# A change to a kernel

A Trainium2 kernel in raw Bass. Each change is traced through the code before it is run; then its result is given, and at the end why.

## The inputs

From the reference program:

~~~python
kernel_name = 'mk_xattn_ffn_d4_seqx_r8_65de11'
~~~

The reference program's inputs, by name, type and shape:

~~~text
x: float32 [2, 256, 512]
ctx_4096: float32 [2, 512, 512]
mask_1x1xSxS2_ff0: float32 [1, 1, 256, 512]
L0_xattn_x1_scale: float32 [1]
L0_xattn_x1_zp: float32 [1]
L0_xattn_x2_scale: float32 [1]
L0_xattn_x2_zp: float32 [1]
L0_ffn_qweight: int32 [8, 512, 16]
L0_ffn_lut4: float32 [512, 16]
L0_ffn_lut8: float32 [512, 256]
L0_ffn_bias: float32 [512]
L1_xattn_Wq_d: float32 [512, 64]
L1_xattn_W_qk: float32 [64, 512]
L1_xattn_Wkv_d: float32 [512, 32]
L1_xattn_Wv_u: float32 [32, 512]
L1_ffn_w_gate: float32 [1376, 512]
L1_ffn_w_up: float32 [1376, 512]
L1_ffn_w_down: float32 [512, 1376]
L1_ffn_s_gate: float32 [1]
L1_ffn_s_up: float32 [1]
L1_ffn_s_down: float32 [1]
L2_xattn_q_proj_w: float32 [4096, 512]
L2_xattn_k_proj_w: float32 [1024, 512]
L2_xattn_v_proj_w: float32 [1024, 512]
L2_xattn_o_proj_w: float32 [512, 4096]
L2_xattn_q_norm_w: float32 [128]
L2_xattn_k_norm_w: float32 [128]
L2_ffn_router_weight: float32 [64, 512]
L2_ffn_router_bias: float32 [64]
L2_ffn_expert_bias: float32 [64, 512]
L3_xattn_conv_w: float32 [1, 2, 7]
L3_xattn_bn_gamma: float32 [1]
L3_xattn_bn_beta: float32 [1]
L3_ffn_Wb: float32 [512, 512]
L3_ffn_bias: float32 [512]
L3_ffn_Wr: float32 [8, 512]
L3_ffn_A: float32 [8, 16, 512]
L3_ffn_Bm: float32 [8, 512, 16]
~~~

## The kernel

This version passes the check below. Parts that the changes do not touch are left out, as marked.

~~~python
from contextlib import ExitStack
import numpy as np
import concourse.bass as bass
from concourse import mybir
F32, BF16, I32, U16, F32R = mybir.dt.float32, mybir.dt.bfloat16, mybir.dt.int32, mybir.dt.uint16, mybir.dt.float32r
ALU = mybir.AluOpType
ACT = mybir.ActivationFunctionType
AX = mybir.AxisListType
P = 128
B, SEQ, D = 2, 256, 512
CTX = 512
TILES = B * SEQ // P
TPB = SEQ // P
KT = D // P
CTILES = B * CTX // P
CPB = CTX // P
EPS = 1e-5
ROUND = 1.5 * 2.0 ** 23
BANKS = 8
class Own:
    def __init__(self, engine, semaphore):
        self.engine, self.semaphore, self.count = engine, semaphore, 0
# ... lines 23 to 25 left out
    def wait(self):
        self.engine.wait_ge(self.semaphore, self.count)
class Core:
    def __init__(self, nc, stack):
        self.nc, self.stack, self.norms, self.turned, self.label = nc, stack, 0, 0, ""
# ... lines 31 to 33 left out
        self.xn = sb("xn", [P, TILES, D], F32)
        self.xnT = sb("xnT", [P, KT, TILES * P], F32)
        self.ctxT = sb("ctxT", [P, KT, B * CTX], F32)
        self.ident = sb("ident", [P, P], F32)
        self.ident16 = sb("ident16", [P, P], BF16)
# ... lines 39 to 47 left out
        self.bank = [stack.enter_context(nc.psum_tensor(f"bank{i}", [P, 512], F32)) for i in range(BANKS)]
# ... lines 49 to 62 left out
        self.tile_xn = self.keep("tile_xn")
# ... lines 64 to 66 left out
    def sbuf(self, name, shape, dtype, stack=None, side="left"):
        return (stack or self.stack).enter_context(self.nc.sbuf_tensor(self.label + name, shape, dtype, side=side))
    def sem(self, name):
        self.used.append(self.nc.alloc_semaphore(name=name))
        return self.used[-1]
# ... lines 72 to 77 left out
    def keep(self, name):
        return self.stack.enter_context(self.nc.semaphore(name))
def at(step, per, c):
    i, offset = step
    return per * offset + c if i is None else i * (2 * per) + (per * offset + c)
def after(step, steps=1):
# ... lines 84 to 87 left out
    def __init__(self, engine, semaphore, i, per, base):
        self.engine, self.semaphore, self.i, self.per, self.base, self.count = engine, semaphore, i, per, base, 0
# ... lines 90 to 92 left out
    def wait(self):
        value = self.base + self.count
        self.engine.wait_ge(self.semaphore, value if self.i is None else self.i * self.per + value)
class StepOwn:
    def __init__(self, engine, semaphore, step, per):
        self.engine, self.semaphore, self.step, self.per, self.count = engine, semaphore, step, per, 0
# ... lines 99 to 101 left out
    def wait(self):
        self.engine.wait_ge(self.semaphore, at(self.step, self.per, self.count))
# ... lines 104 to 119 left out
        to, source = k.xn[:, t, :], k.x[:, t, :]
# ... lines 121 to 144 left out
    v, own = k.nc.vector, k.vown
# ... lines 146 to 188 left out
def tile_centred_scalar(k, m, summed, scratch):
    a = k.nc.scalar
    for t in range(TILES):
# ... lines 192 to 194 left out
        a.activation(scratch, k.x[:, t, :], ACT.Square, bias=k.negmean[:, t:t + 1],
                     accum_out=k.varep[:, t:t + 1]).then_inc(k.tile_variance, 1)
# ... lines 197 to 203 left out
def tile_variance_vector(k, t):
    v, own = k.nc.vector, k.vown
    own(v.bn_stats(k.stats[:, t, :], k.x[:, t, :]))
    own.wait()
    own(v.bn_aggr(k.meanvar[:, t, :], k.stats[:, t, :]))
    own.wait()
    v.tensor_scalar(k.varep[:, t:t + 1], k.meanvar[:, t, 1:2], EPS, None, ALU.add).then_inc(k.tile_variance, 1)
def tile_rows_vector(k, n, t):
    v = k.nc.vector
    v.wait_ge(k.tile_rstd, TILES * n + t + 1)
    v.tensor_scalar(k.xn[:, t, :], k.x[:, t, :], k.meanvar[:, t, 0:1], k.rstd[:, t:t + 1],
                    ALU.subtract, ALU.mult).then_inc(k.tile_xn, 1)
# ... lines 216 to 222 left out
INNER = 1376
IT1 = -(-INNER // P)
TAIL1 = INNER - (IT1 - 1) * P
PIECE = 3 * D
GATE, UP, DOWN = range(3)
class TernaryWeights:
    PIECES = [(GATE, f, P, INNER) for f in range(KT)] + [(UP, f, P, INNER) for f in range(KT)] + \
# ... lines 230 to 235 stand in the diff
        self.dram, self.scratch = dram, scratch
        self.total = small("total", [P, len(self.PIECES)], F32)
        self.sums = small("sums", [P, 3], F32)
        self.bound = small("bound", [P, 2, 3], F32)
        self.winv = small("winv", [P, 3], F32)
        self.wscale = small("wscale", [P, 3], F32)
        self.scales = small("scales", [P, 3], F32)
        self.raw = sb("raw", [P, 2, PIECE], F32)
        self.rounded = sb("rounded", [P, 2, PIECE], BF16)
        names = ("scales_loaded", "zeroed", "summed", "total_psum", "totals_taken", "bounds_ready", "rounded_ready")
        self.scales_loaded, self.zeroed, self.summed, self.total_psum, self.totals_taken, self.bounds_ready, \
# ... lines 247 to 260 stand in the diff
        target = target.rearrange("p (f c) -> p f c", c=D)
    sp.dma_start(target, source).then_inc(tw.loaded[n % 2], 16)
def ternary_sums_sync(k, first, end):
    tw, sp = k.ternary, k.nc.sync
# ... lines 265 to 271 stand in the diff
        sp.dma_start(tw.scales[:, i:i + 1], tw.dram["L1_ffn_" + name].unsqueeze(0).broadcast_to([P, 1]))\
          .then_inc(tw.scales_loaded, 16)
def ternary_sums_scalar(k, i):
    tw, a = k.ternary, k.nc.scalar
    _, _, rows, width = tw.PIECES[i]
    if i == 0:
        a.wait_ge(tw.zeroed, 1)
    a.wait_ge(tw.loaded[i % 2], 16 * (i // 2 + 1))
    raw = tw.raw[0:rows, i % 2, 0:width]
    a.activation(raw, raw, ACT.Abs, accum_out=tw.total[0:rows, i:i + 1]).then_inc(tw.summed, 1)
def ternary_sums_vector(k, i):
    tw, v = k.ternary, k.nc.vector
    _, _, rows, width = tw.PIECES[i]
# ... lines 285 to 289 left out
    tw, pe = k.ternary, k.nc.tensor
    pe.wait_ge(tw.summed, len(tw.PIECES))
    pe.matmul(bank[:, 0:len(tw.PIECES)], k.ones[:, :], tw.total[:, :], start=True, stop=True).then_inc(tw.total_psum, 1)
def ternary_bounds_vector(k, bank):
    tw, v = k.ternary, k.nc.vector
# ... lines 295 to 297 left out
        last = k.vown(v.tensor_reduce(tw.sums[:, w:w + 1], bank[:, tw.FIRST_OF[w]:tw.FIRST_OF[w + 1]], AX.X, ALU.add))
# ... lines 299 to 302 left out
    k.vown(v.tensor_scalar(tw.bound[:, 0, :], tw.sums[:, :], EPS, None, ALU.add))
    k.vown(v.tensor_tensor(tw.wscale[:, :], tw.sums[:, :], tw.scales[:, :], ALU.mult))
    k.vown.wait()
    k.vown(v.reciprocal(tw.winv[:, :], tw.bound[:, 0, :]))
# ... lines 307 to 347 stand in the diff
    k.norms += 2
    k.tile_norms += 1
# ... lines 350 to 356 left out
    CODES = 2 ** PLANES
    OT = D // P
    with ExitStack() as s:
# ... lines 360 to 388 left out
        S_ = {x: k.sem(f"l0_{x}") for x in names}
        WT, C, X, Y, KEYS = k.bank[0:2], k.bank[2:4], k.bank[2:4], k.bank[4:8], (k.bank[1], k.bank[3])
# ... lines 391 to 695 left out
HEADS1, LQ, LKV = 16, D // 8, D // 16
class ContextParts:
# ... lines 698 to 709 stand in the diff
        self.wq = sb("wq", [P, KT, 2 * LQ], F32)
        self.wkv = sb("wkv", [P, KT, P], F32)
        self.raw_v = sb("raw_v", [P, D], F32)
        self.raw_qk = sb("raw_qk", [P, HEADS1 * P], F32)
        self.wqk = sb("wqk", [P, 2, HEADS1 * P], F32R)
        self.wv = sb("wv", [P, D], F32R)
        self.keysT = sb("keysT", [P, B, CTX], F32R)
        self.qk_loaded, self.ctx_loaded, self.wq_loaded, self.wqk_high, self.wqk_low, self.wv_high, self.keys_psum, \
            self.keys_high = (k.keep("l1w_" + x) for x in ("qk_loaded", "ctx_loaded", "wq_loaded", "wqk_high", "wqk_low",
                                                           "wv_high", "keys_psum", "keys_high"))
def latent_loads(k, dram):
    lw, sp = k.latent, k.nc.sync
# ... lines 722 to 731 left out
def layer1_attention(k, dram):
    nc, n, m, lw = k.nc, k.tile_norms - 1, k.turned, k.latent
    k.turned += 1
    following = k.tile_norms
    k.tile_norms += 1
    HEADS, HD = HEADS1, D // HEADS1
    SCALE = LKV ** -0.5
    QUADS = HEADS // 4
    UNITS = TILES * HEADS
    PAIRS = B * HEADS // 2
    FIRST_PAIRS = 4
    COUNT_AT = range(40, 60, 5)
    NORM = range(3)
    MIXED_AT = {1: (0,), 2: (1,), 3: (2, 3)}
# ... lines 746 to 754 stand in the diff
        sums = k.sbuf("sums", [P, TILES, HEADS], F32, s)
        inverse = k.sbuf("inverse", [P, HEADS], F32, s)
        mixedT = k.sbuf("mixedT", [P, D], F32, s)
        mixed = k.sbuf("mixed", [P, D], F32, s)
# ... lines 759 to 763 left out
        S_ = {x: k.sem(f"l1a_{x}") for x in names}
        S, T, O, Q, X = k.bank[0:3], k.bank[3:5], k.bank[5], k.bank[6], k.bank[7]
        first = k.bank[0:2]
        value_bank = lambda r: k.bank[2] if r in (0, 2) else X
        latent_bank = lambda b: (Q, T[0])[b]
        pair_bank = lambda p: O if p < FIRST_PAIRS and p % 2 == 0 else Q
        pair_out = lambda p: (p // (HEADS // 2), slice(p % (HEADS // 2) * 2, p % (HEADS // 2) * 2 + 2))
        def pairs_at(u):
            if u < 8:
                return (FIRST_PAIRS + u // 2,) if u % 2 == 0 else ()
            p = HEADS // 2 + (u - 8) // 4
            return (p,) if u % 4 == 0 and p < PAIRS else ()
        with nc.Block(no_gpsimd_drain=True) as block:
# ... lines 777 to 788 stand in the diff
            def _(pe):
                def queries(p):
# ... lines 791 to 794 left out
                    b, heads = pair_out(p)
# ... lines 796 to 800 left out
                def value_rows(r):
                    if r >= CPB:
                        pe.wait_ge(S_["values_ready"], r)
                    elif r >= 2:
                        pe.wait_ge(S_["values_ready"], r - 1)
                    pe.matmul(value_bank(r)[:, :], keysT[:, r // CPB, (r % CPB) * P:(r % CPB + 1) * P], wv[:, :],
                              start=True, stop=True).then_inc(S_["values_psum"], 1)
                def scores(u):
                    if u >= 3:
                        pe.wait_ge(S_["probs_ready"], u - 2)
# ... lines 811 to 817 stand in the diff
                        pe.wait_ge(S_["probsT_ready"], u - 1)
                    pe.wait_ge(S_["probs_ready"], u + 1)
                    for c in range(CPB):
                        last = pe.transpose(T[u % 2][:, c * P:(c + 1) * P], probs[:, u % 4, c * P:(c + 1) * P],
                                            k.ident[:, :])
                    last.then_inc(S_["probsT_psum"], 1)
                def mix(quad, parts):
# ... lines 825 to 830 left out
                    for c in parts:
                        for i in range(4):
# ... lines 833 to 839 stand in the diff
                def turn_mixed(t):
                    if t >= 1:
# ... lines 842 to 847 left out
                    last.then_inc(S_["mixed_psum"], 1)
# ... lines 849 to 858 left out
                for b in range(B):
                    pe.wait_ge(k.xnT_ready, TILES * m + TPB * (b + 1))
                    rows = slice(b * SEQ, (b + 1) * SEQ)
# ... lines 862 to 875 left out
                for u in range(UNITS):
# ... lines 877 to 885 left out
                    if u % 2 == 1 and u < 2 * CPB:
                        value_rows(CPB + u // 2)
                    if u == 10:
                        pe.wait_ge(S_["values_ready"], B * CPB)
# ... lines 890 to 905 stand in the diff
                    v.wait_ge(S_["scores_psum"], u + 1)
                    v.tensor_reduce(negmax[:, tile(u), head(u):head(u) + 1], S[u % 3][:, :], AX.X, ALU.max, negate=True)\
                     .then_inc(S_["negmax_ready"], 1)
                def divide_mixed(t):
                    v.wait_ge(S_["probs_ready"], HEADS * (t + 1))
                    v.reciprocal(inverse[:, :], sums[:, t, :]).then_inc(S_["inverse_ready"], 1)
                    v.wait_ge(S_["inverse_ready"], t + 1)
                    v.wait_ge(S_["mixed_psum"], t + 1)
                    if t >= 1:
                        v.wait_ge(S_["x_updated"], t)
                    v.tensor_tensor(mixed[:, :].rearrange("p (h d) -> p h d", h=HEADS),
                                    X[:, :].rearrange("p (h d) -> p h d", h=HEADS),
                                    inverse[:, :].unsqueeze(2).broadcast_to([P, HEADS, HD]), ALU.mult)\
                     .then_inc(S_["mixed_ready"], 1)
                def add_mixed(t):
                    v.wait_ge(S_["mixed_ready"], t + 1)
                    v.tensor_tensor(k.x[:, t, :], k.x[:, t, :], mixed[:, :], ALU.add).then_inc(S_["x_updated"], 1)
# ... lines 923 to 949 left out
                for u in range(UNITS):
# ... lines 951 to 961 left out
                        v.wait_ge(S_["x_updated"], tile(u))
# ... lines 963 to 981 left out
                    if u in COUNT_AT:
                        bisection_count(k, own, counts)
                        counts += 1
# ... lines 985 to 993 stand in the diff
            def _(a):
# ... lines 995 to 1001 stand in the diff
                    if u >= 4:
                        a.wait_ge(S_["probsT_psum"], u - 3)
                    a.activation(probs[:, u % 4, :], S[u % 3][:, :], ACT.Exp, bias=negmax[:, tile(u), head(u):head(u) + 1],
                                 accum_out=sums[:, tile(u), head(u):head(u) + 1]).then_inc(S_["probs_ready"], 1)
# ... lines 1006 to 1020 left out
                for b in range(B):
                    a.wait_ge(S_["latent_psum"], b + 1)
# ... lines 1023 to 1028 left out
                for u in range(2):
                    exponentials(u)
# ... lines 1031 to 1042 stand in the diff
    k.tile_norms += 1
    tw = k.ternary
# ... lines 1045 to 1062 stand in the diff
        gamma = k.sbuf("gamma", [P, TILES], F32, s)
        gammae = k.sbuf("gammae", [P, TILES], F32, s)
        ginv = k.sbuf("ginv", [P, TILES], F32, s)
# ... lines 1066 to 1089 stand in the diff
            def _(g):
                k.clear_stale()
                tile_norm_gpsimd(k, n, TILES - 1)
                first_group_split(k)
                for t in range(TPB):
                    tile_norm_gpsimd(k, following, t)
# ... lines 1096 to 1107 stand in the diff
                    for half, (first, last) in enumerate(((0, 8), (8, IT))):
                        a.wait_ge(x8T_psum, 2 * t + half + 1)
                        rows = P if half == 0 else TAIL
                        source = T[half][:, :].bitcast(BF16).rearrange("p (f c) -> p f c", f=8)
                        if half == 0:
                            a.copy(x8T[:, 0:8, t * P:(t + 1) * P], source).then_inc(x8T_ready, 1)
                        else:
                            k.aown(a.copy(x8T[:, 8:IT - 1, t * P:(t + 1) * P], source[:, 0:IT - 9, :]))
                            a.copy(x8T[0:TAIL, IT - 1, t * P:(t + 1) * P], source[0:TAIL, IT - 9, :])\
                             .then_inc(x8T_ready, 1)
                for t in range(TILES):
                    a.wait_ge(gate_scale_ready, t // TPB + 1)
                    for c, (c0, c1) in enumerate(CHUNKS):
                        i = NC * t + c
                        a.wait_ge(gate_psum, i + 1)
                        a.activation(relu[:, i % 2, 0:c1 - c0], G[i % 2][:, 0:c1 - c0], ACT.Relu,
                                     scale=gate_scale[:, t:t + 1]).then_inc(relu_ready, 1)
                        a.wait_ge(relu_ready, i + 1)
                        if i >= 2:
# ... lines 1127 to 1168 stand in the diff
                    v.wait_ge(gate_ready, i + 1)
                    if t >= 2:
                        v.wait_ge(x8_ready, t - 1)
                    v.scalar_tensor_tensor(inner[:, t % 2, c0:c1], U[i % 2][:, 0:c1 - c0], up_scale[:, t:t + 1],
                                           gate[:, i % 2, 0:c1 - c0], ALU.mult, ALU.mult).then_inc(inner_ready, 1)
                def magnitude(t):
                    v.wait_ge(inner_ready, NC * (t + 1))
# ... lines 1176 to 1185 left out
                def rounded(t):
                    if t >= 2:
                        v.wait_ge(x8T_psum, 2 * (t - 1))
                    v.tensor_scalar(x8[:, t % 2, :], inner[:, t % 2, :], ROUND, ROUND, ALU.add, ALU.subtract).then_inc(x8_ready, 1)
                def update(t):
# ... lines 1191 to 1210 stand in the diff
                        tile_variance_vector(k, t - 2)
                    if t + 1 < TILES:
                        inner_chunk(t + 1, 2)
# ... lines 1214 to 1234 stand in the diff
                        if f % 8 == 0 and t >= 1:
                            pe.wait_ge(x8T_ready, 2 * (t - 1) + half + 1)
                        last = pe.transpose(T[half][:, :].bitcast(BF16)[0:rows, f % 8 * P:(f % 8 + 1) * P],
# ... lines 1238 to 1260 stand in the diff
                        rows = P if f < IT - 1 else TAIL
                        if f % 8 == 0:
                            pe.wait_ge(x8T_ready, 2 * t + f // 8 + 1)
# ... lines 1264 to 1278 stand in the diff
                pe.wait_ge(k.group_weights.kv_low, 1)
                pe.wait_ge(k.context.low, KT)
# ... lines 1281 to 1289 left out
class GroupWeights:
    def __init__(self, k, stack, dram):
        sb = lambda name, shape, dtype: k.sbuf("l2_" + name, shape, dtype, stack)
        self.sp = k.nc.sync
        self.ctxT2 = k.context.parts
        self.wq = sb("wq2", [P, 2, KT, GW2], F32R)
        self.wkv = sb("wkv2", [P, 2, KT, 2 * HD2], F32R)
        self.raw_kv = sb("raw_kv", [P, KT, 2 * HD2], F32)
        self.raw_q = sb("raw_qo", [P, KT, GW2], F32)
        self.wq_dram = dram["wqT"].rearrange("(f p) (g c) -> g p f c", p=P, c=GW2)
        self.wkv_dram = dram["wkvT"].rearrange("(f p) (g c) -> g p f c", p=P, c=2 * HD2)
        self.kv_loaded, self.q_loaded, self.kv_high, self.q_high, self.kv_low, self.q_low = (k.keep("l2w_" + x) for x in (
            "kv_loaded", "q_loaded", "kv_high", "q_high", "kv_low", "q_low"))
# ... lines 1303 to 1312 left out
        last = g.tensor_tensor(gw.wkv[:, 1, f:f + 2], gw.raw_kv[:, f:f + 2, :], gw.wkv[:, 0, f:f + 2], ALU.subtract)
# ... lines 1314 to 1318 left out
        last = g.tensor_tensor(gw.wq[:, 1, f], gw.raw_q[:, f, :], gw.wq[:, 0, f], ALU.subtract)
# ... lines 1320 to 1328 left out
def layer2_attention(k, dram):
    nc, n, gw = k.nc, k.tile_norms - 1, k.group_weights
    HEADS, GROUPS, HD, REP, GW = 32, GROUPS2, HD2, REP2, GW2
    STEPS = GROUPS * B
    UNITS = REP * TPB
    PAIRS = REP
    CHUNKS = 1 + TPB
# ... lines 1336 to 1348 left out
    with ExitStack() as s:
# ... lines 1350 to 1353 left out
        rows = k.xn
# ... lines 1355 to 1359 left out
        queriesT = k.sbuf("queriesT2", [P, 2, REP, SEQ], F32R, s)
        headsT = k.sbuf("headsT", [P, 2, REP, SEQ], F32R, s)
        mixed = k.sbuf("mixed2", [P, REP, SEQ], F32, s)
        keysT = k.sbuf("keysT2", [P, 2, B * CTX], F32R, s)
        values = k.sbuf("values2", [P, 2, CTILES, HD], F32R, s)
# ... lines 1365 to 1368 left out
        probsT = k.sbuf("probsT2", [P, 2, 2, CPB, SEQ], F32R, s)
        statistics = k.stats[:, :, :].rearrange("p t s -> p (t s)")
        negmax, sums, inverse = (statistics[:, j * UNITS:(j + 1) * UNITS] for j in range(3))
# ... lines 1372 to 1379 left out
        S_ = {x: k.sem(f"l2a_{x}") for x in names}
        S, T, V, R, J = k.bank[0:2], k.bank[2:4], k.bank[4], k.bank[5], k.bank[6:8]
# ... lines 1382 to 1384 left out
        batch = lambda step: step[1] % B
# ... lines 1386 to 1423 left out
                def run(step, weights=True):
                    if step[1] % 2 == 1:
                        if weights:
                            sp.wait_ge(gw.kv_low, group(step) + 2)
                            gw.load_kv(group(step) + 2)
                        sp.wait_ge(gw.q_low, group(step) + 2)
                        load_o(group(step))
                        sp.wait_ge(S_["o_low"], 2 * group(step) + 2)
                        if weights:
                            gw.load_q(group(step) + 2)
                        else:
                            load_o(group(step) + 1)
                    spread_inverse(step)
# ... lines 1437 to 2082 left out
FRONT_COUNTS = 2
def first_flags(k):
    return k.xnT[:, 0, :].bitcast(BF16).rearrange("p (j c) -> p j c", j=2)
def bisection_count(k, own, j, flags=None):
    own.wait()
    for r in (2 * j, 2 * j + 1):
        own(k.nc.vector.tensor_scalar((k.flags if flags is None else flags)[:, r % 2], row_tile(k.ctxT, r), k.candidate[:, r:r + 1].bitcast(F32), 0.0,
                                      ALU.is_gt, ALU.add, accum_out=k.counts[:, r:r + 1]))
# ... lines 2091 to 2099 left out
    v, two, limit = k.nc.vector, (0, 1), k.found[:, :].bitcast(F32)
# ... lines 2101 to 2137 left out
def tail(k, dram):
# ... lines 2139 to 2146 left out
    with ExitStack() as s:
# ... lines 2148 to 2162 left out
        beta = sb("bn_beta", [P, 1])
# ... lines 2164 to 2194 left out
        S_ = {x: k.sem(f"tail_{x}") for x in names}
        squared = lowT[:, :]
        T = k.bank[0:2]
# ... lines 2198 to 2200 left out
        with nc.Block(no_gpsimd_drain=True) as block:
# ... lines 2202 to 2425 left out
                v.tensor_scalar(z[:, :, :, :], z[:, :, :, :], 0.0, None, ALU.max).then_inc(S_["relu_ready"], 1)
# ... lines 2427 to 2500 left out
            def _(a):
# ... lines 2502 to 2527 left out
                for b in range(B):
                    for f in range(KT):
                        a.wait_ge(S_["parts_ready"], 2 * KT * b + f + 1)
                        last = a.activation(gated[:, 0, f, b, :], parts[:, 0, f, b, :], ACT.Copy,
                                            accum_out=features[:, 1, f, 0, b:b + 1])
# ... lines 2533 to 2550 left out
def build(nc, dram, out):
    ternary = [nc.dram_tensor(f"ternary{w}", (INNER, D) if w == DOWN else (D, INNER), BF16, kind="Internal").ap()
               for w in range(3)]
    inverse = nc.dram_tensor("inverse_sums", (P, 8), F32, kind="Internal").ap()
    with ExitStack() as stack:
        k = Core(nc, stack)
        k.inverse_dram = inverse
        def run(*layers):
            for layer in layers:
# ... lines 2560 to 2574 stand in the diff
    a = {n: np.ascontiguousarray(v) for n, v in inputs.items()}
    ctx = a.pop("ctx_4096")
    a["ctx"] = ctx
    a["ctxT"] = np.ascontiguousarray(ctx.reshape(B * CTX, D).T)
    codes, lut = a.pop("L0_ffn_qweight")[:4], a.pop("L0_ffn_lut4")
# ... lines 2580 to 2589 left out
    for name, source in (("w_gateT", "L1_ffn_w_gate"), ("w_upT", "L1_ffn_w_up"), ("w_downT", "L1_ffn_w_down"),
                         ("routerT", "L2_ffn_router_weight"), ("wbT", "L3_ffn_Wb")):
# ... lines 2592 to 2611 left out
def kernel(**inputs):
# ... lines 2613 to 2618 left out
    for name, a in layout({n: _np.asarray(v) for n, v in inputs.items()}).items():
        arrays[f"in_{name}"] = a
        dram[name] = nc.dram_tensor(f"in_{name}", a.shape, _mybir.dt.from_np(a.dtype), kind="ExternalInput").ap()
# ... lines 2622 to 2624 left out
~~~

## The check

Each version is built for the chip and then run in the instruction-level simulator with its race detector on. The run must end, and the outputs must be finite and agree with the reference within bounds. A version can fail by a data race, a semaphore race, a deadlock, NaN or inf, wrong values, a read of memory that it has not written, or a refusal by the build. The simulator fills memory that was never written with NaN and refuses most reads of bytes that still belong to an earlier tile.

## Change 1, to the kernel above

~~~diff
--- before.py
+++ after.py
@@ -230,6 +230,8 @@
              [(DOWN, f, P, 3 * D) for f in (0, 3, 6)] + [(DOWN, 9, P, D), (DOWN, 10, TAIL1, D)]
     FIRST_OF = (0, 4, 8, 13)
     SUMMED_EARLY = 8
+    ROUNDED = (0, 1, 2, 3, 8, 9, 10, 11, 12, 4, 5, 6, 7)
+    STORED = 9
     def __init__(self, k, stack, dram, scratch):
         sb = lambda name, shape, dtype: k.sbuf("tw_" + name, shape, dtype, stack)
         small = lambda name, shape, dtype: k.sbuf("tw_" + name, shape, dtype)
@@ -247,14 +249,14 @@
             self.rounded_ready = (k.keep("tw_" + x) for x in names)
         self.loaded = [k.keep(f"tw_loaded{p}") for p in range(2)]
         self.stored = [k.keep(f"tw_stored{p}") for p in range(2)]
+        self.gate_loaded = k.keep("tw_gate_loaded")
 def ternary_of(array, w, f, rows, width, tall):
     if w == DOWN:
         return array[f * P:f * P + rows, :] if width == D else array[f * P:f * P + tall, :].rearrange("(f p) c -> p f c", p=P)
     return array[f * P:(f + 1) * P, :]
-def ternary_load(k, i, loads_before):
+def ternary_load(k, i, n):
     tw, sp = k.ternary, k.nc.sync
     w, f, rows, width = tw.PIECES[i]
-    n = loads_before + i
     source = ternary_of(tw.dram[("w_gateT", "w_upT", "w_downT")[w]], w, f, rows, width, 3 * P)
     target = tw.raw[0:rows, n % 2, 0:width]
     if w == DOWN and width > D:
@@ -265,7 +267,7 @@
     for i in range(first, end):
         if i >= 2:
             sp.wait_ge(tw.summed, i - 1)
-        ternary_load(k, i, 0)
+        ternary_load(k, i, i)
 def ternary_scales_sync(k):
     tw, sp = k.ternary, k.nc.sync
     for i, name in enumerate(("s_gate", "s_up", "s_down")):
@@ -307,41 +309,58 @@
     k.vown(v.tensor_scalar(tw.bound[:, 1, :], tw.bound[:, 0, :], -1.0, None, ALU.mult))
     k.vown.wait()
     v.engine_nop().then_inc(tw.bounds_ready, 1)
-def ternary_round_gpsimd(k):
+def ternary_round_gpsimd(k, scores_psum):
     tw, g = k.ternary, k.nc.gpsimd
     g.wait_ge(tw.bounds_ready, 1)
-    for i, (w, f, rows, width) in enumerate(tw.PIECES):
+    for i, piece in enumerate(tw.ROUNDED):
+        w, f, rows, width = tw.PIECES[piece]
         n = len(tw.PIECES) + i
         g.wait_ge(tw.loaded[n % 2], 16 * (n // 2 + 1))
-        if i >= 2:
+        if 2 <= i < tw.STORED:
             g.wait_ge(tw.stored[n % 2], 16 * (i // 2))
+        if i == tw.STORED:
+            g.wait_ge(scores_psum, TPB * HEADS1)
+        rounded = tw.rounded[0:rows, n % 2, 0:width] if i < tw.STORED else k.front.up[:, f, :]
         raw = tw.raw[0:rows, n % 2, 0:width]
         k.pown(g.tensor_scalar(raw, raw, tw.bound[0:rows, 0, w:w + 1], tw.bound[0:rows, 1, w:w + 1], ALU.min, ALU.max))
         k.pown.wait()
         k.pown(g.tensor_scalar(raw, raw, tw.winv[0:rows, w:w + 1], ROUND, ALU.mult, ALU.add))
         k.pown.wait()
-        g.tensor_scalar(tw.rounded[0:rows, n % 2, 0:width], raw, -ROUND, 1.0, ALU.add, ALU.mult)\
+        g.tensor_scalar(rounded, raw, -ROUND, 1.0, ALU.add, ALU.mult)\
          .then_inc(tw.rounded_ready, 1)
-def ternary_round_sync(k):
+def ternary_round_sync(k, latent_psum, quads_done):
     tw, sp = k.ternary, k.nc.sync
     count = len(tw.PIECES)
     def store(i):
-        w, f, rows, width = tw.PIECES[i]
+        w, f, rows, width = tw.PIECES[tw.ROUNDED[i]]
         n = count + i
         sp.wait_ge(tw.rounded_ready, i + 1)
         source = tw.rounded[0:rows, n % 2, 0:width]
         if w == DOWN and width > D:
             source = source.rearrange("p (f c) -> p f c", c=D)
         sp.dma_start(ternary_of(tw.scratch[w], w, f, rows, width, 3 * P), source).then_inc(tw.stored[n % 2], 16)
+    def gate_load(c, target):
+        source = tw.scratch[GATE].rearrange("(f p) c -> p f c", p=P)
+        sp.dma_start(target, source[:, :, 512 * c:min(512 * c + 512, INNER)]).then_inc(tw.gate_loaded, 16)
     sp.wait_ge(tw.summed, count)
-    for i in range(count):
-        if i >= 2:
+    for i, piece in enumerate(tw.ROUNDED):
+        if 2 <= i < tw.STORED + 2:
             store(i - 2)
-        ternary_load(k, i, count)
-    store(count - 2)
-    store(count - 1)
+        elif i >= 2:
+            sp.wait_ge(tw.rounded_ready, i - 1)
+        ternary_load(k, piece, count + i)
+        if i == tw.STORED + 1:
+            for p in range(2):
+                sp.wait_ge(tw.stored[p], 16 * (KT // 2))
+            sp.wait_ge(latent_psum, B)
+            gate_load(0, k.front.gate[0])
+        if i == tw.STORED + 2:
+            gate_load(1, k.front.gate[1])
+        if i == tw.STORED + 3:
+            sp.wait_ge(quads_done, TPB * HEADS1 // 4)
+            gate_load(2, k.front.gate[2])
     for p in range(2):
-        n = [x for x in range(count, 2 * count) if x % 2 == p]
+        n = [x for x in range(count, count + tw.STORED) if x % 2 == p]
         sp.wait_ge(tw.stored[p], 16 * len(n))
 def layer0(k, dram):
     nc, n, m, lw, following = k.nc, k.norms, k.turned, k.latent, k.tile_norms
@@ -698,12 +717,66 @@
     def __init__(self, k, stack):
         self.parts = k.sbuf("context_parts", [P, 2, KT, B * CTX], F32R, stack, side="right")
         self.high, self.low = k.keep("context_high"), k.keep("context_low")
+class FeedForwardFront:
+    def __init__(self, k, stack):
+        right = lambda name, shape, dtype: k.sbuf("front_" + name, shape, dtype, stack, side="right")
+        small = lambda name, shape: right(name, shape, F32)
+        self.values = right("values", [P, CPB, D], F32)
+        self.queries = right("queries", [P, HEADS1, SEQ], F32R)
+        codes = k.nc.alloc_sbuf_tensor_at("front_codes", [P, HEADS1 * SEQ * 2], BF16, offset=k.nc.sbuf_top)[:, :]
+        self.inverse = small("inverse", [P, HEADS1])
+        self.beta, self.betae, self.binv, self.gate_scale, self.up_scale = (
+            small(x, [P, TILES]) for x in ("beta", "betae", "binv", "gate_scale", "up_scale"))
+        passes = self.values[:, :, :].rearrange("p c d -> p (c d)")
+        chunks = k.xnT[:, :, :].rearrange("p f c -> p (f c)").bitcast(BF16).rearrange("p (n f c) -> p n f c", n=2, c=512)
+        u, x, t, g, w = KT * INNER, TILES * D, TPB * D, KT * (INNER - 1024), KT * P
+        self.up = codes[:, 0:u].rearrange("p (f c) -> p f c", f=KT)
+        self.x4 = codes[:, u:u + x].rearrange("p (t c) -> p t c", t=TILES)
+        self.t1 = passes[:, 0:t].rearrange("p (t c) -> p t c", t=TPB)
+        last = passes.bitcast(BF16)[:, 2 * t:2 * t + g].rearrange("p (f c) -> p f c", f=KT)
+        self.gate = (chunks[:, 0], chunks[:, 1], last)
+        self.x4T = (codes[:, u + x:u + x + w].rearrange("p (f c) -> p f c", f=KT),
+                    passes.bitcast(BF16)[:, 2 * t + g:2 * t + g + w].rearrange("p (f c) -> p f c", f=KT))
+        self.beta_ready, self.x4_ready, self.x4T_psum = (k.keep("front_" + x) for x in ("beta_ready", "x4_ready", "x4T_psum"))
+def front_magnitudes_scalar(k, n, t):
+    a, r = k.nc.scalar, k.front
+    a.wait_ge(k.tile_xn, TILES * n + t + 1)
+    a.activation(r.x4[:, t, :], k.xn[:, t, :], ACT.Abs, accum_out=r.beta[:, t:t + 1]).then_inc(r.beta_ready, 1)
+def front_rounded_vector(k, own, h):
+    v, r = k.nc.vector, k.front
+    two, tiles = slice(h * TPB, (h + 1) * TPB), range(h * TPB, (h + 1) * TPB)
+    v.wait_ge(r.beta_ready, TPB * (h + 1))
+    own(v.tensor_scalar(r.beta[:, two], r.beta[:, two], 1.0 / D, None, ALU.mult))
+    own.wait()
+    own(v.tensor_scalar(r.betae[:, two], r.beta[:, two], EPS, None, ALU.add))
+    own.wait()
+    own(v.reciprocal(r.binv[:, two], r.betae[:, two]))
+    own.wait()
+    for t in tiles:
+        own(v.tensor_scalar(r.t1[:, t % TPB, :], k.xn[:, t, :], SQRT7, r.binv[:, t:t + 1], ALU.mult, ALU.mult))
+    own.wait()
+    for t in tiles:
+        own(v.tensor_scalar(r.t1[:, t % TPB, :], r.t1[:, t % TPB, :], ROUND, ROUND, ALU.add, ALU.subtract))
+def front_codes_vector(k, own, h):
+    v, r = k.nc.vector, k.front
+    own.wait()
+    for t in range(h * TPB, (h + 1) * TPB):
+        v.tensor_scalar(r.x4[:, t, :], r.t1[:, t % TPB, :], -8.0, 7.0, ALU.max, ALU.min).then_inc(r.x4_ready, 1)
+def front_turn_tensor(k, t):
+    pe, r = k.nc.tensor, k.front
+    pe.wait_ge(r.x4_ready, t + 1)
+    for f in range(KT):
+        last = pe.transpose(front_turned(k, t)[:, f * P:(f + 1) * P], r.x4[:, t, f * P:(f + 1) * P], k.ident16[:, :])
+    last.then_inc(r.x4T_psum, 1)
+def front_turned(k, t):
+    return k.bank[(6, 5)[t % 2]][:, 0:256].bitcast(BF16)
 def context_split(k):
     c, g = k.context, k.nc.gpsimd
     for f in range(KT):
         g.tensor_copy(c.parts[:, 0, f, :], k.ctxT[:, f, :]).then_inc(c.high, 1)
         g.wait_ge(c.high, f + 1)
         g.tensor_tensor(c.parts[:, 1, f, :], k.ctxT[:, f, :], c.parts[:, 0, f, :], ALU.subtract).then_inc(c.low, 1)
+SQRT7 = float(np.float32(np.sqrt(7.0)))
 class LatentWeights:
     def __init__(self, k, stack):
         sb = lambda name, shape, dtype: k.sbuf("l1_" + name, shape, dtype, stack)
@@ -746,9 +819,9 @@
     head, tile, batch = lambda u: u % HEADS, lambda u: u // HEADS, lambda u: u // (HEADS * TPB)
     with ExitStack() as s:
         wv, keysT = lw.wv, lw.keysT
-        values = k.sbuf("values", [P, CTILES, D], F32, s)
+        values = (k.front.values, k.sbuf("values", [P, CPB, D], F32, s))
         latentT = k.sbuf("latentT", [P, TILES * P], F32R, s)
-        queriesT = k.sbuf("queriesT", [P, B, HEADS, SEQ], F32R, s)
+        queriesT = (k.front.queries, k.sbuf("queriesT", [P, HEADS, SEQ], F32R, s))
         probs = k.sbuf("probs", [P, 4, CTX], F32, s)
         probsT = k.sbuf("probsT", [P, 8, CPB, P], F32, s)
         negmax = k.sbuf("negmax", [P, TILES, HEADS], F32, s)
@@ -777,12 +850,12 @@
             @block.sync
             def _(sp):
                 ternary_sums_sync(k, TernaryWeights.SUMMED_EARLY + 2, len(TernaryWeights.PIECES))
-                ternary_round_sync(k)
+                ternary_round_sync(k, S_["latent_psum"], S_["quads_done"])
             @block.gpsimd
             def _(g):
                 k.clear_stale()
                 context_split(k)
-                ternary_round_gpsimd(k)
+                ternary_round_gpsimd(k, S_["scores_psum"])
                 for t in range(TILES - 1):
                     tile_norm_gpsimd(k, following, t)
             @block.tensor
@@ -811,7 +884,7 @@
                     if u % 2 == 0 and tile(u) % TPB == 0:
                         pe.wait_ge(S_["queries_low"], batch(u) * HEADS // 2 + head(u) // 2 + 1)
                     q = tile(u) % TPB
-                    pe.matmul(S[u % 3][:, :], queriesT[:, batch(u), head(u), q * P:(q + 1) * P], keysT[:, batch(u), :],
+                    pe.matmul(S[u % 3][:, :], queriesT[batch(u)][:, head(u), q * P:(q + 1) * P], keysT[:, batch(u), :],
                               start=True, stop=True).then_inc(S_["scores_psum"], 1)
                 def turn(u):
                     if u >= 2:
@@ -833,7 +906,7 @@
                             u = 4 * quad + i
                             h = head(u)
                             last = pe.matmul(O[i * HD:(i + 1) * HD, quad % QUADS * P:(quad % QUADS + 1) * P],
-                                             values[:, batch(u) * CPB + c, h * HD:(h + 1) * HD], probsT[:, u % 8, c, :],
+                                             values[batch(u)][:, c, h * HD:(h + 1) * HD], probsT[:, u % 8, c, :],
                                              start=c == 0, stop=c == CPB - 1)
                     if CPB - 1 in parts:
                         last.then_inc(S_["quads_done"], 1)
@@ -890,16 +963,18 @@
                         ternary_totals_tensor(k, X)
                 mix(UNITS // 4 - 1, range(CPB))
                 turn_mixed(TILES - 1)
+                for t in range(TPB):
+                    front_turn_tensor(k, t)
             @block.vector
             def _(v):
                 own = k.vown
                 def value_copy(r):
                     v.wait_ge(S_["values_psum"], r + 1)
-                    v.tensor_copy(values[:, r, :], value_bank(r)[:, :]).then_inc(S_["values_ready"], 1)
+                    v.tensor_copy(values[r // CPB][:, r % CPB, :], value_bank(r)[:, :]).then_inc(S_["values_ready"], 1)
                 def queries_low(p):
                     v.wait_ge(S_["queries_high"], p + 1)
                     b, heads = pair_out(p)
-                    now = queriesT[P // 2:P, b, heads, :]
+                    now = queriesT[b][P // 2:P, heads, :]
                     v.tensor_tensor(now, pair_bank(p)[P // 2:P, :].rearrange("p (h q) -> p h q", h=2), now, ALU.subtract)\
                      .then_inc(S_["queries_low"], 1)
                 def maximum(u):
@@ -985,9 +1060,12 @@
                         if counts == 4:
                             bisection_update(k, own)
                 assert counts == 4, counts
-                divide_mixed(TILES - 1)
-                add_mixed(TILES - 1)
-                v.wait_ge(S_["x_updated"], TILES)
+                front_rounded_vector(k, own, 0)
+                front_codes_vector(k, own, 0)
+                v.wait_ge(S_["probs_ready"], UNITS)
+                own(v.reciprocal(k.front.inverse[:, :], sums[:, TILES - 1, :]))
+                v.wait_ge(S_["mixed_psum"], TILES)
+                v.wait_ge(S_["x_updated"], TILES - 1)
                 own.wait()
                 v.wait_ge(k.tile_xn, TILES * (following + 1) - 1)
             @block.scalar
@@ -995,7 +1073,7 @@
                 def queries_high(p):
                     a.wait_ge(S_["queries_psum"], p + 1)
                     b, heads = pair_out(p)
-                    a.copy(queriesT[:, b, heads, :], pair_bank(p)[:, :].rearrange("p (h q) -> p h q", h=2))\
+                    a.copy(queriesT[b][:, heads, :], pair_bank(p)[:, :].rearrange("p (h q) -> p h q", h=2))\
                      .then_inc(S_["queries_high"], 1)
                 def exponentials(u):
                     a.wait_ge(S_["negmax_ready"], u + 1)
@@ -1031,12 +1109,16 @@
                 for u in range(UNITS):
                     if u + 2 < UNITS:
                         exponentials(u + 2)
+                    if u == 60:
+                        front_magnitudes_scalar(k, following, 0)
                     if u % 4 != 3:
                         copy_turned(u)
                     for p in pairs_at(u):
                         queries_high(p)
                     if u % HEADS == 2 and u > HEADS:
                         copy_mixed(tile(u) - 1)
+                front_magnitudes_scalar(k, following, 1)
+                front_magnitudes_scalar(k, following, 2)
                 copy_mixed(TILES - 1)
 def layer1_ffn(k, dram):
     nc, n, following = k.nc, k.tile_norms - 1, k.tile_norms
@@ -1045,18 +1127,12 @@
     I, IT, TAIL, wscale = INNER, IT1, TAIL1, tw.wscale
     CHUNKS = [(c, min(c + 512, I)) for c in range(0, I, 512)]
     NC = len(CHUNKS)
-    SQRT7 = float(np.float32(np.sqrt(7.0)))
     with ExitStack() as s:
-        wgu = k.sbuf("wgu", [P, 2, KT, I], BF16, s)
+        r = k.front
         wd = k.sbuf("wd", [P, IT, D], BF16, s)
-        t1 = k.sbuf("t1", [P, TILES, D], F32, s)
-        x4 = k.sbuf("x4", [P, TILES, D], BF16, s)
-        x4T = k.sbuf("x4T", [P, KT, TILES * P], BF16, s)
-        beta = k.sbuf("beta", [P, TILES], F32, s)
-        betae = k.sbuf("betae", [P, TILES], F32, s)
-        binv = k.sbuf("binv", [P, TILES], F32, s)
-        gate_scale = k.sbuf("gate_scale", [P, TILES], F32, s)
-        up_scale = k.sbuf("up_scale", [P, TILES], F32, s)
+        own_x4T = k.sbuf("x4T", [P, TPB, KT, P], BF16, s)
+        x4T = (*r.x4T, own_x4T[:, 0], own_x4T[:, 1])
+        gate_scale, up_scale = r.gate_scale, r.up_scale
         relu = k.sbuf("relu", [P, 2, 512], F32, s)
         gate = k.sbuf("gate", [P, 2, 512], F32, s)
         inner = k.sbuf("inner", [P, 2, I], F32, s)
@@ -1066,24 +1142,18 @@
         x8 = k.sbuf("x8", [P, 2, I], BF16, s)
         x8T = k.sbuf("x8T", [P, IT, TILES * P], BF16, s)
         down_scale, down_psum = k.down_scale, k.down_psum
-        loaded = [k.sem(f"l1f_loaded_{x}") for x in range(NC)] + [k.sem("l1f_loaded_down")]
-        x4_ready, x4T_psum, x4T_ready, gate_psum, up_psum, relu_ready, gate_ready, inner_ready, x8_ready, x8T_psum, \
+        down_loaded = k.sem("l1f_down_loaded")
+        x4T_ready, gate_psum, up_psum, relu_ready, gate_ready, inner_ready, x8_ready, x8T_psum, \
             x8T_ready, x_updated, gate_scale_ready = (k.sem(f"l1f_{x}") for x in (
-                "x4_ready", "x4T_psum", "x4T_ready", "gate_psum", "up_psum", "relu_ready", "gate_ready", "inner_ready",
+                "x4T_ready", "gate_psum", "up_psum", "relu_ready", "gate_ready", "inner_ready",
                 "x8_ready", "x8T_psum", "x8T_ready", "x_updated", "gate_scale_ready"))
-        beta_ready = k.sem("l1f_beta_ready")
-        half = lambda h: slice(h * TPB, (h + 1) * TPB)
         G, U, T, O = k.bank[0:2], k.bank[2:4], k.bank[4:6], k.bank[6:8]
         with nc.Block(no_gpsimd_drain=True) as block:
             @block.sync
             def _(sp):
-                for c, (c0, c1) in enumerate(CHUNKS):
-                    for w in (GATE, UP):
-                        sp.dma_start(wgu[:, w, :, c0:c1], tw.scratch[w].rearrange("(f p) c -> p f c", p=P)[:, :, c0:c1])\
-                          .then_inc(loaded[c], 16)
                 sp.dma_start(wd[:, 0:IT - 1, :], tw.scratch[DOWN][0:(IT - 1) * P, :].rearrange("(f p) c -> p f c", p=P))\
-                  .then_inc(loaded[NC], 16)
-                sp.dma_start(wd[0:TAIL, IT - 1, :], tw.scratch[DOWN][(IT - 1) * P:I, :]).then_inc(loaded[NC], 16)
+                  .then_inc(down_loaded, 16)
+                sp.dma_start(wd[0:TAIL, IT - 1, :], tw.scratch[DOWN][(IT - 1) * P:I, :]).then_inc(down_loaded, 16)
                 k.group_weights.load_kv(0)
                 k.group_weights.load_q(0)
             @block.gpsimd
@@ -1096,12 +1166,8 @@
             @block.scalar
             def _(a):
                 def x4T_copy(t):
-                    a.wait_ge(x4T_psum, t + 1)
-                    a.copy(x4T[:, :, t * P:(t + 1) * P],
-                           T[t % 2][:, 0:256].bitcast(BF16).rearrange("p (f c) -> p f c", f=KT)).then_inc(x4T_ready, 1)
-                for t in range(TILES):
-                    a.wait_ge(k.tile_xn, TILES * n + t + 1)
-                    a.activation(t1[:, t, :], k.xn[:, t, :], ACT.Abs, accum_out=beta[:, t:t + 1]).then_inc(beta_ready, 1)
+                    a.wait_ge(r.x4T_psum, t + 1)
+                    a.copy(x4T[t], front_turned(k, t).rearrange("p (f c) -> p f c", f=KT)).then_inc(x4T_ready, 1)
                 x4T_copy(0)
                 x4T_copy(1)
                 def x8T_copy(t):
@@ -1127,42 +1193,35 @@
                             a.wait_ge(inner_ready, i - 1)
                         a.activation(gate[:, i % 2, 0:c1 - c0], relu[:, i % 2, 0:c1 - c0], ACT.Square)\
                          .then_inc(gate_ready, 1)
-                    if t == 0:
+                        if i == 0:
+                            front_magnitudes_scalar(k, n, TILES - 1)
+                        if (t, c) == (2, 0):
+                            x8T_copy(0)
+                    if t == 1:
                         x4T_copy(2)
                         x4T_copy(3)
-                    if t >= 1:
+                    if t >= 2:
                         x8T_copy(t - 1)
                 x8T_copy(TILES - 1)
             @block.vector
             def _(v):
                 own = k.vown
-                tile_variance_vector(k, TILES - 1)
-                def quantise4(h):
-                    v.wait_ge(beta_ready, TPB * (h + 1))
-                    own(v.tensor_scalar(beta[:, half(h)], beta[:, half(h)], 1.0 / D, None, ALU.mult))
+                def scales(h):
+                    two = slice(h * TPB, (h + 1) * TPB)
+                    own(v.tensor_scalar(r.betae[:, two], r.beta[:, two], SQRT7, 1.0 / SQRT7, ALU.mult, ALU.mult))
                     own.wait()
-                    own(v.tensor_scalar(betae[:, half(h)], beta[:, half(h)], EPS, None, ALU.add))
-                    own.wait()
-                    own(v.reciprocal(binv[:, half(h)], betae[:, half(h)]))
-                    own.wait()
-                    tiles = range(h * TPB, (h + 1) * TPB)
-                    for t in tiles:
-                        own(v.tensor_scalar(t1[:, t, :], k.xn[:, t, :], SQRT7, binv[:, t:t + 1], ALU.mult, ALU.mult))
-                    own.wait()
-                    for t in tiles:
-                        own(v.tensor_scalar(t1[:, t, :], t1[:, t, :], ROUND, ROUND, ALU.add, ALU.subtract))
-                    own.wait()
-                    for t in tiles:
-                        v.tensor_scalar(x4[:, t, :], t1[:, t, :], -8.0, 7.0, ALU.max, ALU.min).then_inc(x4_ready, 1)
-                    own(v.tensor_scalar(betae[:, half(h)], beta[:, half(h)], SQRT7, 1.0 / SQRT7, ALU.mult, ALU.mult))
-                    own.wait()
-                    own(v.tensor_scalar(up_scale[:, half(h)], betae[:, half(h)], wscale[:, UP:UP + 1], None, ALU.mult))
-                    own(v.tensor_scalar(gate_scale[:, half(h)], betae[:, half(h)], wscale[:, GATE:GATE + 1], None, ALU.mult))
+                    own(v.tensor_scalar(up_scale[:, two], r.betae[:, two], wscale[:, UP:UP + 1], None, ALU.mult))
+                    own(v.tensor_scalar(gate_scale[:, two], r.betae[:, two], wscale[:, GATE:GATE + 1], None, ALU.mult))
                     own.wait()
                     v.engine_nop().then_inc(gate_scale_ready, 1)
-                quantise4(0)
-                tile_rows_vector(k, n, TILES - 1)
-                quantise4(1)
+                def attention_update():
+                    mixed = inner[:, 1, 0:D]
+                    own(v.tensor_tensor(mixed.rearrange("p (h d) -> p h d", h=HEADS1),
+                                        k.bank[7][:, :].rearrange("p (h d) -> p h d", h=HEADS1),
+                                        r.inverse[:, :].unsqueeze(2).broadcast_to([P, HEADS1, D // HEADS1]), ALU.mult))
+                    own.wait()
+                    own(v.tensor_tensor(k.x[:, TILES - 1, :], k.x[:, TILES - 1, :], mixed, ALU.add))
+                    own.wait()
                 def inner_chunk(t, c):
                     i, (c0, c1) = NC * t + c, CHUNKS[c]
                     v.wait_ge(up_psum, i + 1)
@@ -1191,20 +1250,25 @@
                     v.wait_ge(down_psum, t + 1)
                     v.scalar_tensor_tensor(k.x[:, t, :], O[t % 2][:, :], down_scale[:, t:t + 1], k.x[:, t, :],
                                            ALU.mult, ALU.add).then_inc(x_updated, 1)
-                bisection_count(k, own, 0, first_flags(k))
-                for c in range(NC):
-                    inner_chunk(0, c)
-                    if c == 0:
-                        bisection_count(k, own, 1, first_flags(k))
+                scales(0)
+                attention_update()
+                tile_variance_vector(k, TILES - 1)
+                inner_chunk(0, 0)
+                tile_rows_vector(k, n, TILES - 1)
+                inner_chunk(0, 1)
+                front_rounded_vector(k, own, 1)
+                inner_chunk(0, 2)
+                front_codes_vector(k, own, 1)
+                scales(1)
                 for t in range(TILES):
                     magnitude(t)
+                    if t + 1 < TILES:
+                        inner_chunk(t + 1, 0)
                     scaled(t)
                     if t + 1 < TILES:
-                        inner_chunk(t + 1, 0)
+                        inner_chunk(t + 1, 1)
                     own.wait()
                     rounded(t)
-                    if t + 1 < TILES:
-                        inner_chunk(t + 1, 1)
                     if t >= 2:
                         update(t - 2)
                         v.wait_ge(x_updated, t - 1)
@@ -1214,21 +1278,16 @@
                 own.wait()
                 for t in range(TPB):
                     tile_rows_vector(k, following, t)
+                for j in range(FRONT_COUNTS):
+                    bisection_count(k, own, j, first_flags(k))
+                own.wait()
                 v.wait_ge(k.tile_xn, TILES * following + TPB)
             @block.tensor
             def _(pe):
-                def turn4(t):
-                    pe.wait_ge(x4_ready, t + 1)
-                    if t >= 2:
-                        pe.wait_ge(x4T_ready, t - 1)
-                    for f in range(KT):
-                        last = pe.transpose(T[t % 2][:, 0:256].bitcast(BF16)[:, f * P:(f + 1) * P],
-                                            x4[:, t, f * P:(f + 1) * P], k.ident16[:, :])
-                    last.then_inc(x4T_psum, 1)
-                turn4(0)
-                turn4(1)
                 def turn8(t):
                     pe.wait_ge(x8_ready, t + 1)
+                    if t == 0:
+                        pe.wait_ge(x4T_ready, TILES)
                     for f in range(IT):
                         rows = P if f < IT - 1 else TAIL
                         half = f // 8
@@ -1238,23 +1297,22 @@
                                             x8[:, t % 2, f * P:f * P + rows], k.ident16[:, :])
                         if f in (7, IT - 1):
                             last.then_inc(x8T_psum, 1)
-                def gate_up(t):
+                def gate_up(t, chunks):
                     pe.wait_ge(x4T_ready, t + 1)
-                    for c, (c0, c1) in enumerate(CHUNKS):
-                        i = NC * t + c
-                        if t == 0:
-                            pe.wait_ge(loaded[c], 32)
+                    for c in chunks:
+                        i, (c0, c1) = NC * t + c, CHUNKS[c]
                         if i >= 2:
                             pe.wait_ge(relu_ready, i - 1)
                             pe.wait_ge(inner_ready, i - 1)
                         for w, bank, ready in ((GATE, G, gate_psum), (UP, U, up_psum)):
                             for f in range(KT):
-                                last = pe.matmul(bank[i % 2][:, 0:c1 - c0], x4T[:, f, t * P:(t + 1) * P],
-                                                 wgu[:, w, f, c0:c1], start=f == 0, stop=f == KT - 1)
+                                last = pe.matmul(bank[i % 2][:, 0:c1 - c0], x4T[t][:, f, :],
+                                                 r.gate[c][:, f, :] if w == GATE else r.up[:, f, c0:c1],
+                                                 start=f == 0, stop=f == KT - 1)
                             last.then_inc(ready, 1)
                 def down(t):
                     if t == 0:
-                        pe.wait_ge(loaded[NC], 32)
+                        pe.wait_ge(down_loaded, 32)
                     if t >= 2:
                         pe.wait_ge(x_updated, t - 1)
                     for f in range(IT):
@@ -1264,15 +1322,19 @@
                         last = pe.matmul(O[t % 2][:, :], x8T[0:rows, f, t * P:(t + 1) * P], wd[0:rows, f, :],
                                          start=f == 0, stop=f == IT - 1)
                     last.then_inc(down_psum, 1)
-                gate_up(0)
-                turn4(2)
-                turn4(3)
-                gate_up(1)
+                pe.wait_ge(tw.gate_loaded, 16 * NC)
+                pe.wait_ge(tw.rounded_ready, len(tw.PIECES))
+                gate_up(0, range(NC))
+                gate_up(1, range(NC))
+                for t in range(TPB, TILES):
+                    pe.wait_ge(x4T_ready, t - 1)
+                    front_turn_tensor(k, t)
+                gate_up(2, range(1))
                 turn8(0)
-                gate_up(2)
+                gate_up(2, range(1, NC))
                 down(0)
                 turn8(1)
-                gate_up(3)
+                gate_up(3, range(NC))
                 down(1)
                 turn8(2)
                 pe.wait_ge(relu_ready, NC * TILES)
@@ -2560,15 +2622,19 @@
                 k.begin(layer)
                 layer(k, dram)
         with ExitStack() as context:
+            front = ExitStack()
             with ExitStack() as first:
                 k.ternary = TernaryWeights(k, first, dram, ternary)
                 k.latent = LatentWeights(k, first)
                 run(layer0)
                 k.context = ContextParts(k, context)
+                k.front = FeedForwardFront(k, front)
                 run(layer1_attention)
             with ExitStack() as third:
                 k.group_weights = GroupWeights(k, third, dram)
-                run(layer1_ffn, layer2_attention)
+                run(layer1_ffn)
+                front.close()
+                run(layer2_attention)
         k.out = out
         run(tail)
 def layout(inputs):
~~~

### Trace

1. Hunks, in the diff's order.
 - `ROUNDED`, `STORED = 9`: rounding order of the 13 ternary pieces is gate, down, up.
 - `ternary_load(k, i, n)`: load index explicit; new semaphore `gate_loaded`.
 - `ternary_round_gpsimd`: the four up pieces go to `k.front.up` instead of `tw.rounded`.
 - `ternary_round_sync`: nine stores, three gate loads into `xnT` and `front.values`.
 - `FeedForwardFront`: right-side `values`, `queries`, an alias `codes`, views, three semaphores, helper functions.
 - Attention: `values` and `queriesT` become per-batch tuples; sync, gpsimd, tensor, vector and scalar tails get front work, the tensor part in banks 6 and 5; the last attention update leaves.
 - FFN: the gate and up weight loads go, the update of tile 3 arrives, chunk order changes, `bisection_count` moves to the end.
 - `build`: `front` closes before layer 2.

2. Do the views fit? `queries` is 16·256·4 = 16384 bytes; `codes` is 8192 BF16, also 16384. Up is 4·1376 = 5504 elements, `x4` reaches 7552, `x4T[0]` reaches 8064 of 8192. `passes` is 2048 F32 = 4096 BF16: `t1` covers 0 to 2048, the last gate chunk 4·352 = 1408 reaches 3456, `x4T[1]` reaches 3968. `xnT` is 2048 F32 = 4096 BF16, exactly two chunks of 4·512. None overlap. `codes` is placed at `k.nc.sbuf_top` right after `queries` on the right side, so it lies over `queries` if that top is the lower end of the right stack, which its use here implies; no printed line defines it.

3. Space. Attention splits the same totals and adds `inverse` (64 bytes) and five 16-byte tensors. FFN loses `wgu` (22016), `t1` (8192), `x4` (4096) and half of `x4T` (2048), and gains about 24.7 KB, so it shrinks.

4. Raw slots and loads. With n = 13 + i, `loaded[n % 2]` is awaited at `16 * (n // 2 + 1)`. For i = 0, n = 13, slot 1 wants 112, the seventh load of that parity. At i = 10, `store(8)` waits `rounded_ready` 9 before slot 1 is loaded again; at i = 11 and 12 the `elif` waits for 10 and 11. Each slot is free in time.

5. Can `sp.wait_ge(tw.stored[p], 16 * (KT // 2))`, that is 32, be met by a mixture of stores? The Trainium skill (DMA page) warns that two DMAs in flight on one semaphore can fill each other's count. On parity 1 the stores are i = 0, 2, 4, 6, 8. Gpsimd waits 16 at i = 2, 32 at i = 4, 48 at i = 6, 64 at i = 8, and each store follows its rounding. Parity 0 likewise has 16, 32, 48 at i = 3, 5, 7. So only one store per semaphore is in flight, and by i = 10 both 32s are already surely reached. Final waits are 80 and 64 for five and four stores. Gate rows in DRAM are therefore landed before `gate_load(0)`.

6. Are the reused bytes free?
 - `up` over `queries`: gpsimd at i = 9 waits `scores_psum` 32, and batch 0 is units 0 to 31.
 - `xnT`: `sp.wait_ge(latent_psum, B)` follows both latent products.
 - The last gate chunk: `quads_done` 8 covers units 0 to 31, all reads of `values[0]`.
 - `x4[0]` at scalar u = 60: `exponentials(62)` waited `negmax_ready` 63, past score 31.
 - `t1` on vector: after the loop, where `divide_mixed(1)` has waited `mixed_psum` 2, behind quads 0 to 7.

7. Can u = 60 deadlock? It waits `tile_xn` for tile 0. Gpsimd gets there after 13 roundings, needing SP loads and 32 scores. SP's wait on `quads_done` comes after its last load (i = 12 = STORED + 3). Copies of mixed tiles 0, 1, 2 on scalar are at u = 18, 34, 50, before 60, so variance is not held back by this wait. The exact vector lines that call it are left out. The cycle closes nowhere in what is printed.

8. Quantisation in attention. `beta_ready` 2 orders scalar before vector; `xn` is covered through it. `own.wait()` stands between each dependent pair, which the Trainium skill (Vector page) makes necessary since the drain does not protect a same-engine read. `front_codes_vector` waits before reading `t1`, and `x4_ready` releases the PE.

9. Banks. `front_turned` uses bank 6 for even t and bank 5 for odd. Bank 6's last pair, p = 15, is done at u = 36 and its low part is awaited before scores. Bank 5 is O, read by `copy_mixed(3)`; `turn_mixed(3)` consumes that copy earlier on the PE. Bank 7 keeps tile 3 for `attention_update`; `down(1)` is its next writer, behind `x8_ready`, which vector issues later than `own.wait()`. For t = 2 and 3 the PE waits `x4T_ready` 1 and 2, freeing banks 6 and 5. `turn8(0)` waits `x4T_ready` 4 before bank 5, and `down(0)` in bank 6 follows.

10. FFN order by hand. Vector: `scales(0)`, update, variance 3, `inner_chunk(0, 0)`. Scalar has gate 0 ready before it blocks in `front_magnitudes_scalar(k, n, 3)`; vector then runs `tile_rows_vector`, releasing it. `inner_chunk(0, 1)` and `front_rounded_vector(1)` with `beta_ready` 4 follow. PE chunk i = 5 wants `inner_ready` 4, from `inner_chunk(1, 0)`, which needs only `up_psum` 4 and `gate_ready` 4. PE turns 2 and 3 need `x4_ready` 4, given before that. Scalar finishes i = 5 and copies; `gate_up(2, 0)` runs.

11. Middle and last. `turn8(0)` needs `x8_ready` 1, issued after `inner_chunk(1, 1)`. Scalar copies x8T of tile 0 after i = 6. `gate_up(2)` i = 8 wants `inner_ready` 7 = `inner_chunk(2, 0)`, whose gate is i = 6: met. `turn8(1)` wants `x8_ready` 2, after `inner_chunk(2, 1)`, gate i = 7: met. `gate_up(3)` i = 11 wants 10 = `inner_chunk(3, 0)`, after `magnitude(2)`: met. `update(0)` at t = 2 wants `down_psum` 1, already queued before `turn8(1)`. No cycle.

12. Scratch. `mixed` is `inner[:, 1, 0:D]`, not written by a chunk until t = 1, after `own.wait()`. `r.inverse` lies in the front and is waited for by the closing `own.wait()` of attention. `t1` for h = 1 stays clear of the gate chunk and `x4T[1]`.

13. `first_flags` writes `xnT`, where gate chunks 0 and 1 live. Could the PE still read them? The counts come after the last updates, so `down_psum` puts all of `gate_up(3)` before them.

14. PE's `gate_loaded` 48 is the full count of three loads, and `rounded_ready` 13 covers `up`. Right-side frees are last-in first-out, with `context_parts` beneath. `SQRT7` exists at module level before use.

15. Weighing: the riskiest access is `gate_load(0)` into `xnT` with its DRAM source; `latent_psum` and the serialised `stored` counts close it. The remaining doubt is the alias address and omitted lines. No fault is found, so a pass is forecast.

Verdict before the run: it passes the check (chance of passing: 81 in 100).

### Result

The version passed the check. It also gave the right result on a Trainium2 chip.

## Why change 1 passed

A near version failed with a data race:

~~~text
PsumBankConflict: PSUM bank conflict (core 0): Activation READ(bank6) and the earlier PE WRITE(bank6) both use PSUM bank 6, partitions 0-31, and nothing orders them: the earlier instruction is PE instruction #925 and engine Activation is only synchronized with PE instructions through #921.
Prior Instruction I-2986 :  PE Matmult out=[dt.bfloat16@bank6_set+896:[[1024, 128], [1, 128]]] in=[dt.bfloat16@ident16_set:[[128, 128], [1, 128]], dt.bfloat16@front_codes_692_set+7424:[[8192, 128], [1, 128]]] start_tensor_calc=True stop_tensor_calc=True is_transpose=True tile_size=(128, 128) tile_position=(0, 0)  update:S[front_x4T_psum]++1
[cut]
~~~

From that version to this one:

~~~diff
--- before.py
+++ after.py
@@ -770,5 +770,5 @@
     last.then_inc(r.x4T_psum, 1)
 def front_turned(k, t):
-    return k.bank[6][:, t % 2 * 256:(t % 2 + 1) * 256].bitcast(BF16)
+    return k.bank[(6, 5)[t % 2]][:, 0:256].bitcast(BF16)
 def context_split(k):
     c, g = k.context, k.nc.gpsimd
@@ -1287,4 +1287,6 @@
                 def turn8(t):
                     pe.wait_ge(x8_ready, t + 1)
+                    if t == 0:
+                        pe.wait_ge(x4T_ready, TILES)
                     for f in range(IT):
                         rows = P if f < IT - 1 else TAIL
@@ -1312,5 +1314,4 @@
                     if t == 0:
                         pe.wait_ge(down_loaded, 32)
-                        pe.wait_ge(x4T_ready, TILES)
                     if t >= 2:
                         pe.wait_ge(x_updated, t - 1)
~~~

A place that was easy to break is the hand-over of turned codes from the PE to ScalarE. The PE writes tile 3 right after tile 2; its only wait on the copies is `pe.wait_ge(x4T_ready, t - 1)`, that is 2 for t = 3, which covers the copies of tiles 0 and 1. ScalarE may then still be in `x4T_copy(2)`.

In the near version both parities sat in halves of bank 6. The printed write is tile 3, f = 3: `front_codes` offset 5504 + 3·512 + 3·128 = 7424, bank offset 512 + 384 = 896. Activation is synchronized through PE #921, and tile 3's four transposes end at #925, so, if the waits between them are not counted, #921 is tile 2's last. The read is therefore likely `x4T_copy(2)`, which waits `x4T_psum` 3. The rule, in the message and the Trainium skill's PSUM page, is that disjoint columns of one bank and quadrant still collide.

Here `k.bank[(6, 5)[t % 2]][:, 0:256]` separates the tiles, and the same wait of 2 now proves bank 5 free. Bank 5 is also `T[1]`, written by `turn8(0)` from f = 8, so `pe.wait_ge(x4T_ready, TILES)` moved ahead of it. `down(0)`, which writes bank 6, comes later on the PE and stays covered.

The trace in hindsight. The forecast was right. Step 9 decided it: it put even and odd tiles in banks 6 and 5, matched `x4T_ready` 1 and 2 to them, and found the wait of 4 before `turn8(0)`. Step 15 ranked `gate_load(0)` as riskiest; the near run broke at the turn bank instead. Step 2's reading of `sbuf_top` as the address of `queries` was a guess; the pass and the chip's right result make it likely sound. Steps 6 (`divide_mixed(1)`) and 7 (variance calls) leaned on left-out lines.

To carry over. When a change lets the PE fill one PSUM tile while another engine copies the previous one, check that the two tiles lie in different banks or quadrants, since separate columns do not help, and that each bank's next user on another engine waits for the copy.
